# A change to a kernel

A Trainium2 kernel in Tile for eight cores. Each change is traced through the code before it is run; then its result is given, and at the end why.

## The inputs

From the reference program:

~~~python
kernel_name = 'mk_sandwich_d1_jaxref_r4_0ccf14'
_drawn_inputs = setup_float32
def setup_float32(seed: int=0):
    np.random.seed(seed)
    _w = jnp.asarray
    def _L0_attn_setup():
        import jax, jax.numpy as jnp
        import numpy as np
        HIDDEN = 256
        NUM_HEAD = 16
        HEAD_DIM = HIDDEN // NUM_HEAD
        B, S = (2, 512)
        key = jax.random.key(0)
        ks = jax.random.split(key, 9)
        std = 1.0 / np.sqrt(HIDDEN)
        x = jax.random.normal(ks[0], (B, S, HIDDEN), dtype=jnp.float32)
        Wq = jax.random.normal(ks[1], (HIDDEN, HIDDEN), dtype=jnp.float32) * std
        Wk = jax.random.normal(ks[2], (HIDDEN, HIDDEN), dtype=jnp.float32) * std
        Wv = jax.random.normal(ks[3], (HIDDEN, HIDDEN), dtype=jnp.float32) * std
        Wo = jax.random.normal(ks[4], (HIDDEN, HIDDEN), dtype=jnp.float32) * std
        bq = jax.random.normal(ks[5], (HIDDEN,), dtype=jnp.float32) * std
        bk = jax.random.normal(ks[6], (HIDDEN,), dtype=jnp.float32) * std
        bv = jax.random.normal(ks[7], (HIDDEN,), dtype=jnp.float32) * std
        bo = jax.random.normal(ks[8], (HIDDEN,), dtype=jnp.float32) * std
        return {'x': x, 'Wq': Wq, 'bq': bq, 'Wk': Wk, 'bk': bk, 'Wv': Wv, 'bv': bv, 'Wo': Wo, 'bo': bo}
    _L0_attn_in = _L0_attn_setup()
    def _L0_ffn_setup():
        import jax, jax.numpy as jnp
        import numpy as np
        HIDDEN = 256
        INTER = 1024
        key = jax.random.key(0)
        k1, k2, k3, k4, k5 = jax.random.split(key, 5)
        hidden_states = jax.random.normal(k1, (4, 512, HIDDEN), dtype=jnp.float32)
        W1 = jax.random.normal(k2, (HIDDEN, INTER), dtype=jnp.float32) * (1.0 / np.sqrt(HIDDEN))
        b1 = jax.random.normal(k3, (INTER,), dtype=jnp.float32) * 0.02
        W2 = jax.random.normal(k4, (INTER, HIDDEN), dtype=jnp.float32) * (1.0 / np.sqrt(INTER))
        b2 = jax.random.normal(k5, (HIDDEN,), dtype=jnp.float32) * 0.02
        return {'hidden_states': hidden_states, 'W1': W1, 'b1': b1, 'W2': W2, 'b2': b2}
    _L0_ffn_in = _L0_ffn_setup()
    _d = {'L0_attn_x': _L0_attn_in['x'], 'L0_attn_Wq': _L0_attn_in['Wq'], 'L0_attn_bq': _L0_attn_in['bq'], 'L0_attn_Wk': _L0_attn_in['Wk'], 'L0_attn_bk': _L0_attn_in['bk'], 'L0_attn_Wv': _L0_attn_in['Wv'], 'L0_attn_bv': _L0_attn_in['bv'], 'L0_attn_Wo': _L0_attn_in['Wo'], 'L0_attn_bo': _L0_attn_in['bo'], 'L0_ffn_W1': _L0_ffn_in['W1'], 'L0_ffn_b1': _L0_ffn_in['b1'], 'L0_ffn_W2': _L0_ffn_in['W2'], 'L0_ffn_b2': _L0_ffn_in['b2']}
    _x0 = _d['L0_attn_x']
    _d['L0_attn_x'] = jax.random.normal(jax.random.fold_in(jax.random.key(0), 1), (1, 4096, 256), dtype=_x0.dtype)
    del _x0
    return _d
def setup_float32(seed=0):
    import zlib
    import numpy as np
    out = dict(_drawn_inputs(seed))
    spreads = {}
    factors = {'L0_attn_bk': 8.0, 'L0_ffn_b1': 4.787, 'L0_ffn_b2': 3.454}
    for name, (base, spread) in spreads.items():
        noise = np.random.default_rng([zlib.crc32(name.encode()), seed]).standard_normal(out[name].shape)
        drawn = base * np.exp(spread * noise) if base else spread * noise
        out[name] = jnp.asarray(drawn.astype(out[name].dtype))
    for name, factor in factors.items():
        out[name] = (out[name] * factor).astype(out[name].dtype)
    return out
def setup_inputs():
    return {k: jnp.asarray(v).astype(jnp.bfloat16) for k, v in setup_float32(0).items()}
~~~

## The kernel

This version passes the check below.

~~~python
import numpy as np
import concourse.bass as bass
import concourse.tile as tile
from concourse import mybir
BF = mybir.dt.bfloat16
F32 = mybir.dt.float32
ALU = mybir.AluOpType
ACTF = mybir.ActivationFunctionType
NCH = 4
ORDER = [3, 0, 1, 2]
EPS = 1e-5
GROUPS = [list(range(8))]
def input_shard_spec():
    return {}
def _consts():
    import ml_dtypes
    ident = np.eye(128, dtype=np.float32).astype(ml_dtypes.bfloat16)
    p = np.arange(128)
    par = np.stack([(p // 16) % 2 == 0, (p // 16) % 2 == 1], 1).astype(np.float32).astype(ml_dtypes.bfloat16)
    di = np.arange(16)
    mask = np.stack([(8 * di[None, :] + r >= p[:, None]) for r in range(8)], 0)
    mask = mask.transpose(1, 0, 2).astype(np.float32).astype(ml_dtypes.bfloat16)
    return ident, par, mask
DIAG = [
    [(0, 0), (1, 0)],
    [(0, 1), (1, 1), (0, 6)],
    [(0, 2), (1, 2), (0, 4)],
    [(0, 3), (1, 3), (0, 5), (1, 5)],
]
DIAG_HALF = [(1, 4), (1, 6), (0, 7), (1, 7)]
def make_sets(c):
    banks = []
    full = [[(0, t, 0, 128), (1, t, 0, 128)] for t in range(8 * c)]
    diag = [[(b, 8 * c + e, 16 * e, 128 - 16 * e) for b, e in row] for row in [DIAG_HALF] + DIAG]
    for us in (full + diag[1:] + diag[:1] if c == ORDER[0] else diag + full):
        for j in range(4):
            banks.append((j, us, sum(2 * u[3] for u in us)))
    sets, cur = [], []
    for bk_ in banks:
        if len(cur) == 3 or (cur and cur[0][2] != bk_[2]):
            sets.append(cur)
            cur = []
        cur.append(bk_)
    sets.append(cur)
    return sets
def kernel(tc, ins, outs):
    nc = tc.nc
    x = ins["L0_attn_x"]
    out = outs[0]
    ident_np, par_np, mask_np = _consts()
    ident_d = nc.inline_tensor(ident_np, name="c_ident")
    par_d = nc.inline_tensor(par_np, name="c_par")
    mask_d = nc.inline_tensor(mask_np, name="c_mask")
    from contextlib import ExitStack
    with ExitStack() as st:
        cp = st.enter_context(tc.sbuf_pool(name="cp", bufs=1))
        wp = st.enter_context(tc.sbuf_pool(name="wp", bufs=2))
        pp = st.enter_context(tc.sbuf_pool(name="pp", bufs=10))
        ps = st.enter_context(tc.psum_pool(name="ps", bufs=1))
        st.enter_context(tc.manual_schedule())
        xf = x[0]
        xk_v = xf.rearrange("(g i p) d -> g p i d", i=4, p=128)
        xo_v = xf.rearrange("(g r p) d -> g p r d", r=8, p=128)
        xq_v = xf.rearrange("(c p r) d -> c p r d", p=128, r=8)
        xk = [cp.tile([128, 4, 256], BF, name=f"xk{g}") for g in range(2)]
        xo = cp.tile([128, 3, 256], BF, name="xo")
        xq = cp.tile([128, NCH, 256], BF, name="xq")
        ident = cp.tile([128, 128], BF, name="ident")
        wk = cp.tile([128, 2, 256], BF, name="wk")
        wq = cp.tile([128, 2, 256], BF, name="wq")
        wv = cp.tile([128, 2, 256], BF, name="wv")
        bk = cp.tile([128, 2], BF, name="bk")
        par = cp.tile([128, 2], BF, name="par")
        brow = cp.tile([128, 512], BF, name="brow")
        ones0 = cp.tile([128, 512], BF, name="ones0")
        bvB = cp.tile([128, 256], BF, name="bvB")
        mask = cp.tile([128, 16], BF, name="mask")
        epsT = cp.tile([128, 1], F32, name="epsT")
        neghalf = cp.tile([128, 8], F32, name="neghalf")
        scr = cp.tile([128, 2], F32, name="scr")
        c0 = ORDER[0]
        pidA = nc.scalar.partition_id()
        nc.sync.dma_start(out=xk[0][:, 0:1, :], in_=xk_v[0, :, 0:1, :])
        nc.sync.dma_start(out=xk[0][:, 1:4, :], in_=xk_v[0, :, 1:4, :])
        nc.scalar.dma_start(out=xq[:, c0, :].unsqueeze(1), in_=xq_v[c0, :, bass.ds(pidA, 1), :])
        nc.sync.dma_start(out=ident[:], in_=ident_d[:])
        nc.scalar.dma_start(out=xo[:, 0, :].unsqueeze(1), in_=xo_v[1, :, bass.ds(pidA, 1), :])
        nc.sync.dma_start(out=wk[:], in_=ins["L0_attn_Wk"].rearrange("(k p) n -> p k n", p=128))
        nc.sync.dma_start(out=wq[:], in_=ins["L0_attn_Wq"].rearrange("(k p) n -> p k n", p=128))
        nc.vector.memset(epsT[:], EPS)
        nc.vector.memset(brow[:], 0.0)
        nc.vector.memset(ones0[:], 0.0)
        nc.vector.memset(ones0[0:1, :], 1.0)
        nc.sync.dma_start(out=brow[0:1, 0:256], in_=ins["L0_attn_bk"][:].unsqueeze(0))
        nc.sync.dma_start(out=brow[0:1, 256:512], in_=ins["L0_attn_bq"][:].unsqueeze(0))
        nc.sync.dma_start(out=par[:], in_=par_d[:])
        nc.sync.dma_start(out=bk[:], in_=ins["L0_attn_bk"].rearrange("(b p) -> p b", p=128))
        nc.sync.dma_start(out=wv[:], in_=ins["L0_attn_Wv"].rearrange("(k p) n -> p k n", p=128))
        nc.sync.dma_start(out=bvB[:], in_=ins["L0_attn_bv"][:].partition_broadcast(128))
        nc.sync.dma_start(out=xk[1][:], in_=xk_v[1])
        pid = nc.sync.partition_id()
        for G in (1, 2):
            nc.sync.dma_start(out=xo[:, G, :].unsqueeze(1), in_=xo_v[G + 1, :, bass.ds(pid, 1), :])
        for c in ORDER[1:]:
            nc.sync.dma_start(out=xq[:, c, :].unsqueeze(1), in_=xq_v[c, :, bass.ds(pid, 1), :])
        nc.sync.dma_start(out=mask[:].unsqueeze(1), in_=mask_d[:, bass.ds(pid, 1), :])
        V = [cp.tile([128, 4, 16, 32], BF, name=f"V{g}") for g in range(2)]
        KT = [cp.tile([128, 2, 512], BF, name=f"KT{g}") for g in range(2)]
        KVo = [cp.tile([128, 768], BF, name=f"KVo{G}") for G in range(3)]
        KVg = [cp.tile([128, 8, 768], BF, name=f"KVg{G}") for G in range(3)]
        Y = [cp.tile([128, 256], BF, name=f"Y{c}") for c in range(NCH)]
        every = [cp.tile([128, 8, 256], BF, name=f"E{c}") for c in range(NCH)]
        OnT = [cp.tile([128, 16, 32], BF, name=f"OnT{i}") for i in range(2)]
        Qz = {c: cp.tile([128, 2, 2, 128], BF, name=f"Qz{c}") for c in range(NCH)}
        parf = cp.tile([128, 2], F32, name="parf")
        wo = cp.tile([128, 4, 256], BF, name="wo")
        w1 = cp.tile([128, 2, 1024], BF, name="w1")
        w2 = cp.tile([128, 8, 256], BF, name="w2")
        b1p = cp.tile([128, 1024], BF, name="b1p")
        b2p = cp.tile([128, 256], BF, name="b2p")
        def ktile(t, r, b):
            if t < 8:
                return KT[t // 4][r, b, (t % 4) * 128:(t % 4 + 1) * 128]
            return KVg[t // 8 - 1][r, t % 8, b * 128:(b + 1) * 128]
        def vtile(t, head):
            if t < 8:
                return V[t // 4][:, t % 4, head, :]
            return KVg[t // 8 - 1][:, t % 8, 256 + 32 * head:288 + 32 * head]
        def vo(G):
            return KVo[G][:, 256:768].rearrange("p (h d) -> p h d", d=32)
        cc = st.enter_context(tc.collective(
            replica_groups=GROUPS, shared_outs=[k[:] for k in KVg] + [e[:] for e in every], sems=3 + NCH))
        nc.gpsimd.memset(neghalf[:], -0.5)
        nc.gpsimd.memset(vo(0)[:, :, 16:32], 1.0)
        nc.gpsimd.memset(V[0][:, :, :, 16:32], 1.0)
        def rstd(mv, i0, n, tag):
            rs = wp.tile([128, n], F32, tag="rs" + tag, name="rs")
            nc.gpsimd.tensor_scalar(out=rs[:], in0=mv[:, i0:i0 + n, 1], scalar1=EPS, scalar2=None, op0=ALU.add)
            nc.gpsimd.tensor_tensor(out=rs[:], in0=rs[:], in1=neghalf[:, 0:n], op=ALU.pow)
            return rs
        def rstd_sqrt(mv, i0, n, tag):
            rs = wp.tile([128, n], F32, tag="rs" + tag, name="rs")
            nc.scalar.activation(rs[:], mv[:, i0:i0 + n, 1], ACTF.Sqrt, bias=epsT[:])
            return rs
        def bnst(stt, srcs, i0=0):
            for i, src in enumerate(srcs):
                nc.vector.bn_stats(stt[:, i0 + i, :], src)
        def bnag(mv, stt, n, i0=0):
            for i in range(n):
                nc.vector.bn_aggr(mv[:, i0 + i, :], stt[:, i0 + i, :])
        def stats(srcs, mv):
            stt = wp.tile([128, 4, 6], F32, tag="stt", bufs=4, name="stt")
            bnst(stt, srcs)
            bnag(mv, stt, len(srcs))
        def norm(out_, src, mv, rs, i):
            nc.vector.tensor_scalar(out=out_, in0=src, scalar1=mv[:, i, 0:1], scalar2=rs[:, i:i + 1],
                                    op0=ALU.subtract, op1=ALU.mult)
        def mbank():
            return ps.tile([128, 512], F32, tag="m", bufs=1, name="mbank")
        def transposes(dst, xn, n):
            for i in range(n):
                for k in range(2):
                    nc.tensor.transpose(dst[:, k, i * 128:(i + 1) * 128],
                                        xn[:, i, k * 128:(k + 1) * 128], ident[:])
        def vproj(pv, xT, i):
            for k in range(2):
                nc.tensor.matmul(pv, lhsT=xT[:, k, i * 128:(i + 1) * 128], rhs=wv[:, k, :],
                                 start=(k == 0), stop=(k == 1))
        def vevac(dst, pv):
            n = dst.shape[1] if len(dst.shape) == 4 else None
            bv = bvB[:].rearrange("p (h d) -> p h d", d=16)
            if n is None:
                nc.vector.tensor_tensor(out=dst, in0=pv.rearrange("p (h d) -> p h d", d=16), in1=bv, op=ALU.add)
            else:
                nc.vector.tensor_tensor(out=dst, in0=pv.rearrange("p i (h d) -> p i h d", d=16),
                                        in1=bv.unsqueeze(1).to_broadcast([128, n, 16, 16]), op=ALU.add)
        def kproj(pk, xT, b, n0, n):
            for k in range(2):
                nc.tensor.matmul(pk, lhsT=wk[:, k, b * 128:(b + 1) * 128], rhs=xT[:, k, n0:n0 + n],
                                 start=(k == 0), stop=(k == 1))
        def kprojb(pk, xT, n0, n):
            for b in range(2):
                for k in range(2):
                    nc.tensor.matmul(pk[:, b, :], lhsT=wk[:, k, b * 128:(b + 1) * 128], rhs=xT[:, k, n0:n0 + n],
                                     start=(k == 0), stop=False)
                nc.tensor.matmul(pk[:, b, :], lhsT=brow[:, b * 128:(b + 1) * 128], rhs=ones0[:, 0:n],
                                 start=False, stop=True)
        readyK, readyV, readyQ = set(), set(), set()
        def send(G):
            inc = cc.remote_dma_broadcast_einops(KVg[G][:], KVo[G][:], remote_sem=cc.sems[G], repeat="R p f -> S p R f")
            cc.wait_inc(cc.sems[G], inc, acquire=[KVg[G][:]])
            readyK.update(range(8 * G + 8, 8 * G + 16))
            readyV.update(range(8 * G + 8, 8 * G + 16))
        nc.scalar.activation(scr[:, 0:1], epsT[:], ACTF.Sqrt)
        warm = ps.tile([128, 512], F32, tag="o", bufs=1, name="warm")
        def warmup(n):
            for _ in range(n):
                nc.tensor.matmul(warm[:], lhsT=ones0[:, 0:128], rhs=ones0[:], start=True, stop=True)
        warmup(10)
        stA = wp.tile([128, 5, 6], F32, tag="stA", bufs=1, name="stA")
        mvA = wp.tile([128, 4, 2], F32, tag="mvA", bufs=1, name="mvA")
        mvQ = wp.tile([128, 1, 2], F32, tag="mvQ", bufs=1, name="mvQ")
        xnA = wp.tile([128, 2, 256], BF, tag="xnA", bufs=1, name="xnA")
        xnB = wp.tile([128, 3, 256], BF, tag="xnB", bufs=1, name="xnB")
        bnst(stA, [xk[0][:, i, :] for i in range(4)])
        bnag(mvA, stA, 4)
        rsA = rstd_sqrt(mvA, 0, 4, "A")
        nc.vector.bn_stats(stA[:, 4, :], xq[:, c0, :])
        nc.vector.bn_aggr(mvQ[:, 0, :], stA[:, 4, :])
        rsQ = rstd_sqrt(mvQ, 0, 1, "Q")
        nc.scalar.activation(scr[:, 1:2], rsQ[:], ACTF.Exp)
        nc.vector.reciprocal(rsA[:], rsA[:])
        norm(xnA[:, 0, :], xk[0][:, 0, :], mvA, rsA, 0)
        nc.vector.reciprocal(rsQ[:], rsQ[:])
        norm(xnA[:, 1, :], xq[:, c0, :], mvQ, rsQ, 0)
        norm(xnB[:, 0, :], xk[0][:, 1, :], mvA, rsA, 1)
        SA = ps.tile([128, 3, 512], F32, tag="s", bufs=2, name="SA")
        SB = ps.tile([128, 3, 512], F32, tag="s", bufs=2, name="SB")
        ptA = SA[:, 0, :].bitcast(BF)[:, 0:512].rearrange("p (k f) -> p k f", k=2)
        transposes(ptA, xnA, 2)
        xTA = wp.tile([128, 2, 256], BF, tag="xTA", bufs=1, name="xTA")
        nc.vector.tensor_copy(xTA[:], ptA)
        pkA = SA[:, 1, 0:256].rearrange("p (b f) -> p b f", b=2)
        pqA = SA[:, 2, 0:256].rearrange("p (b f) -> p b f", b=2)
        for b in range(2):
            for k in range(2):
                nc.tensor.matmul(pqA[:, b, :], lhsT=wq[:, k, b * 128:(b + 1) * 128], rhs=xTA[:, k, 128:256],
                                 start=(k == 0), stop=False)
            nc.tensor.matmul(pqA[:, b, :], lhsT=brow[:, 256 + b * 128:384 + b * 128], rhs=ones0[:, 0:128],
                             start=False, stop=True)
        kprojb(pkA, xTA, 0, 128)
        for i in (1, 2):
            norm(xnB[:, i, :], xk[0][:, 1 + i, :], mvA, rsA, 1 + i)
        nc.gpsimd.tensor_copy(parf[:], par[:])
        nc.scalar.activation(Qz[c0][:, 0, :, :], pqA, ACTF.Copy, scale=parf[:, 0:1])
        nc.vector.tensor_scalar(out=Qz[c0][:, 1, :, :], in0=pqA, scalar1=parf[:, 1:2], scalar2=None, op0=ALU.mult)
        nc.scalar.copy(KT[0][:, :, 0:128], pkA)
        readyK.add(0)
        readyQ.add(c0)
        def prologue_B():
            ptB = SB[:, 0, :].bitcast(BF)[:, 0:768].rearrange("p (k f) -> p k f", k=2)
            transposes(ptB, xnB, 3)
            xTB = wp.tile([128, 2, 384], BF, tag="xTB", bufs=1, name="xTB")
            nc.vector.tensor_copy(xTB[:], ptB)
            for b in range(2):
                kproj(SB[:, 1 + b, 0:384], xTB, b, 0, 384)
                nc.vector.tensor_scalar(out=KT[0][:, b, 128:512], in0=SB[:, 1 + b, 0:384], scalar1=bk[:, b:b + 1],
                                        scalar2=None, op0=ALU.add)
            readyK.update((1, 2, 3))
            return xTB
        def background(xTB):
            mvC = wp.tile([128, 5, 2], F32, tag="mvC", bufs=1, name="mvC")
            stC = wp.tile([128, 5, 6], F32, tag="stC", bufs=1, name="stC")
            xnC1 = wp.tile([128, 2, 256], BF, tag="xnC1", bufs=1, name="xnC1")
            xnC2 = wp.tile([128, 3, 256], BF, tag="xnC2", bufs=1, name="xnC2")
            src = [xo[:, 0, :]] + [xk[1][:, i, :] for i in range(4)]
            bnst(stC, src[0:2])
            bnag(mvC, stC, 2)
            rsC1 = rstd(mvC, 0, 2, "C1")
            bnst(stC, src[2:5], 2)
            bnag(mvC, stC, 3, 2)
            rsC2 = rstd(mvC, 2, 3, "C2")
            for i in range(2):
                norm(xnC1[:, i, :], src[i], mvC, rsC1, i)
            mbV = ps.tile([128, 512], F32, tag="o", bufs=1, name="mbV")
            pv = mbV[:].rearrange("p (i n) -> p i n", i=2)
            vproj(pv[:, 0, :], xTA, 0)
            vproj(pv[:, 1, :], xTB, 0)
            vevac(V[0][:, 0:2, :, 0:16], pv)
            readyV.update((0, 1))
            yield
            pt = mbank()[:].bitcast(BF)[:, 0:512].rearrange("p (k f) -> p k f", k=2)
            transposes(pt, xnC1, 2)
            xTC1 = wp.tile([128, 2, 256], BF, tag="xTC1", bufs=1, name="xTC1")
            nc.vector.tensor_copy(xTC1[:], pt)
            for i in range(3):
                nc.vector.tensor_scalar(out=xnC2[:, i, :], in0=src[2 + i], scalar1=mvC[:, 2 + i, 0:1],
                                        scalar2=rsC2[:, i:i + 1], op0=ALU.subtract, op1=ALU.mult)
            yield
            pkt = mbank()
            pk = pkt[:].rearrange("p (b f) -> p b f", b=2)
            kprojb(pk, xTC1, 0, 256)
            pvt = ps.tile([128, 512], F32, tag="o", bufs=1, name="pvt")
            pv = pvt[:].rearrange("p (i n) -> p i n", i=2)
            for i in range(2):
                vproj(pv[:, i, :], xTC1, i)
            nc.vector.tensor_copy(KVo[0][:, 0:256].rearrange("p (b f) -> p b f", b=2), pk[:, :, 0:128])
            vevac(vo(0)[:, :, 0:16], pv[:, 0, :])
            send(0)
            nc.vector.tensor_copy(KT[1][:, :, 0:128], pk[:, :, 128:256])
            readyK.add(4)
            nc.gpsimd.memset(V[1][:, :, :, 16:32], 1.0)
            pt = mbank()[:].bitcast(BF)[:, 0:768].rearrange("p (k f) -> p k f", k=2)
            transposes(pt, xnC2, 3)
            xTC2 = wp.tile([128, 2, 384], BF, tag="xTC2", bufs=1, name="xTC2")
            nc.vector.tensor_copy(xTC2[:], pt)
            yield
            pk = mbank()
            kproj(pk[:, 0:384], xTC2, 0, 0, 384)
            nc.vector.tensor_scalar(out=KT[1][:, 0, 128:512], in0=pk[:, 0:384], scalar1=bk[:, 0:1],
                                    scalar2=None, op0=ALU.add)
            pk = ps.tile([128, 512], F32, tag="o", bufs=1, name="pk2")
            kproj(pk[:, 0:384], xTC2, 1, 0, 384)
            vevac(V[1][:, 0, :, 0:16], pv[:, 1, :])
            readyV.add(4)
            nc.vector.tensor_scalar(out=KT[1][:, 1, 128:512], in0=pk[:, 0:384], scalar1=bk[:, 1:2],
                                    scalar2=None, op0=ALU.add)
            readyK.update((5, 6, 7))
            yield
            pv = mbank()[:].rearrange("p (i n) -> p i n", i=2)
            for i in range(2):
                vproj(pv[:, i, :], xTB, 1 + i)
            vevac(V[0][:, 2:4, :, 0:16], pv)
            readyV.update((2, 3))
            yield
            mvD = wp.tile([128, 2, 2], F32, tag="mvD", bufs=1, name="mvD")
            xnD = wp.tile([128, 2, 256], BF, tag="xnD", bufs=1, name="xnD")
            stats([xo[:, 1 + i, :] for i in range(2)], mvD)
            rsD = rstd(mvD, 0, 2, "D")
            yield
            pv = mbank()[:].rearrange("p (i n) -> p i n", i=2)
            for i in range(2):
                vproj(pv[:, i, :], xTC2, i)
            vevac(V[1][:, 1:3, :, 0:16], pv)
            readyV.update((5, 6))
            for G in (1, 2):
                nc.gpsimd.memset(vo(G)[:, :, 16:32], 1.0)
            for i in range(2):
                norm(xnD[:, i, :], xo[:, 1 + i, :], mvD, rsD, i)
            yield
            mb = mbank()
            pt = mb[:].bitcast(BF)[:, 0:512].rearrange("p (k f) -> p k f", k=2)
            transposes(pt, xnD, 2)
            xTD = wp.tile([128, 2, 256], BF, tag="xTD", bufs=1, name="xTD")
            vproj(mb[:, 256:512], xTC2, 2)
            nc.vector.tensor_copy(xTD[:], pt)
            vevac(V[1][:, 3, :, 0:16], mb[:, 256:512])
            readyV.add(7)
            yield
            pk = mbank()[:].rearrange("p (b f) -> p b f", b=2)
            for b in range(2):
                kproj(pk[:, b, :], xTD, b, 0, 256)
            for b in range(2):
                for G in (1, 2):
                    nc.vector.tensor_scalar(out=KVo[G][:, b * 128:(b + 1) * 128],
                                            in0=pk[:, b, (G - 1) * 128:G * 128], scalar1=bk[:, b:b + 1],
                                            scalar2=None, op0=ALU.add)
            yield
            pv = mbank()[:].rearrange("p (i n) -> p i n", i=2)
            for i in range(2):
                vproj(pv[:, i, :], xTD, i)
            for G in (1, 2):
                vevac(vo(G)[:, :, 0:16], pv[:, G - 1, :])
                send(G)
            yield
            late_loads()
            cs = ORDER[1:]
            mv = wp.tile([128, 3, 2], F32, tag="mvq", bufs=1, name="mvq")
            xn = wp.tile([128, 3, 256], BF, tag="xnq", bufs=1, name="xnq")
            stats([xq[:, c, :] for c in cs], mv)
            rs = rstd(mv, 0, 3, "q")
            yield
            for i, c in enumerate(cs):
                norm(xn[:, i, :], xq[:, c, :], mv, rs, i)
            yield
            pt = mbank()[:].bitcast(BF)[:, 0:768].rearrange("p (k f) -> p k f", k=2)
            transposes(pt, xn, 3)
            xT = wp.tile([128, 2, 384], BF, tag="xTq", bufs=1, name="xTq")
            nc.vector.tensor_copy(xT[:], pt)
            yield
            for b in range(2):
                pq = mbank()
                for k in range(2):
                    nc.tensor.matmul(pq[:, 0:384], lhsT=wq[:, k, b * 128:(b + 1) * 128], rhs=xT[:, k, :],
                                     start=(k == 0), stop=False)
                nc.tensor.matmul(pq[:, 0:384], lhsT=brow[:, 256 + b * 128:384 + b * 128], rhs=ones0[:, 0:384],
                                 start=False, stop=True)
                for i, c in enumerate(cs):
                    for q in range(2):
                        nc.vector.tensor_scalar(out=Qz[c][:, q, b, :], in0=pq[:, i * 128:(i + 1) * 128],
                                                scalar1=parf[:, q:q + 1], scalar2=None, op0=ALU.mult)
                yield
                yield
            readyQ.update(cs)
        def late_loads():
            nc.gpsimd.memset(wo[:], 0.0)
            for i in range(2):
                nc.gpsimd.memset(OnT[i][:, :, 16:32], 0.0)
                nc.gpsimd.memset(OnT[i][:, :, 16:17], 1.0)
            nc.gpsimd.memset(b1p[:], 0.0)
            nc.gpsimd.memset(b2p[:], 0.0)
            wo_v = ins["L0_attn_Wo"].rearrange("(b j q d) n -> j b d q n", b=2, j=4, q=2)
            for j in range(4):
                for b in range(2):
                    nc.sync.dma_start(out=wo[32 * j:32 * j + 16, 2 * b:2 * b + 2, :], in_=wo_v[j, b])
            nc.sync.dma_start(out=wo[16:17, 0, :], in_=ins["L0_attn_bo"][:].unsqueeze(0))
            nc.sync.dma_start(out=w1[:], in_=ins["L0_ffn_W1"].rearrange("(k p) n -> p k n", p=128))
            nc.sync.dma_start(out=w2[:], in_=ins["L0_ffn_W2"].rearrange("(k p) n -> p k n", p=128))
            nc.sync.dma_start(out=b1p[0:1, :], in_=ins["L0_ffn_b1"][:].unsqueeze(0))
            nc.sync.dma_start(out=b2p[0:1, :], in_=ins["L0_ffn_b2"][:].unsqueeze(0))
        def scores(c, s):
            S = ps.tile([128, 3, 512], F32, tag="s", bufs=2, name="S")
            offs = [0] * len(s)
            nu = max(len(us) for _, us, _ in s)
            assert c in readyQ
            for k in range(nu):
                for i, (j, us, _) in enumerate(s):
                    if k >= len(us):
                        continue
                    b, t, q0, w = us[k]
                    assert t in readyK, t
                    r = slice(32 * j, 32 * j + 32)
                    nc.tensor.matmul(
                        S[:, i, offs[i]:offs[i] + 2 * w],
                        lhsT=ktile(t, r, b),
                        rhs=Qz[c][r, :, b, q0:q0 + w],
                        start=True, stop=True, tile_position=(32 * j, 0))
                    offs[i] += 2 * w
            return S
        def exps(c, s, S):
            w = s[0][2]
            P = pp.tile([128, 3, 512], BF, tag="P", name="P")
            nc.scalar.activation(P[:, 0:len(s), 0:w], S[:, 0:len(s), 0:w], ACTF.Exp, scale=0.25)
            i = 0
            while i < len(s):
                us = s[i][1]
                n = 1
                while i + n < len(s) and s[i + n][1] == us:
                    n += 1
                off = 0
                runs = []
                for b, t, q0, w_ in us:
                    if t < 8 * c:
                        off += 2 * w_
                        continue
                    if runs and runs[-1][2] == w_:
                        runs[-1][1] += 2
                    else:
                        runs.append([off, 2, w_])
                    off += 2 * w_
                for o, cnt, w_ in runs:
                    ap = P[:, i:i + n, o:o + cnt * w_].rearrange("p n (m w) -> p n m w", w=w_)[:, :, :, 0:16]
                    nc.vector.tensor_tensor(
                        out=ap, in0=ap,
                        in1=mask[:].unsqueeze(1).unsqueeze(1).to_broadcast([128, n, cnt, 16]),
                        op=ALU.mult)
                i += n
            return P
        OTs, started = {}, set()
        def pv_row(c, row, last):
            if c not in OTs:
                OTs[c] = ps.tile([128, 4, 128], F32, tag="o", bufs=1, name="OT")
            OT = OTs[c]
            off = 0
            for b, t, q0, w in row[0][2]:
                assert t in readyV, t
                for q in range(2):
                    for j, (P, i, us) in enumerate(row):
                        nc.tensor.matmul(
                            OT[32 * j:32 * j + 32, 2 * b + q, q0:q0 + w],
                            lhsT=vtile(t, 8 * b + 2 * j + q),
                            rhs=P[:, i, off + q * w:off + (q + 1) * w],
                            start=((c, j) not in started), stop=last,
                            tile_position=(0, 32 * j), skip_group_check=True)
                        started.add((c, j))
                off += 2 * w
        nfront = [0]
        def front(c, OT):
            ot = wp.tile([128, 16, 32], F32, tag="ot", name="ot")
            nc.vector.transpose(out=ot[:].rearrange("p b d -> p (b d)"), in_=OT[:].rearrange("p g q -> p (g q)"))
            rc = wp.tile([128, 16], F32, tag="rc", name="rc")
            nc.vector.reciprocal(rc[:], ot[:, :, 16])
            onT = OnT[nfront[0] % 2]
            nfront[0] += 1
            nc.vector.tensor_tensor(out=onT[:, :, 0:16], in0=ot[:, :, 0:16],
                                    in1=rc[:].unsqueeze(2).to_broadcast([128, 16, 16]), op=ALU.mult)
            On = wp.tile([128, 4, 128], BF, tag="On", name="On")
            nc.vector.transpose(out=On[:].rearrange("p g q -> p (g q)"), in_=onT[:].rearrange("p b d -> p (b d)"))
            return On
        def epilogue_gen(c, On, tail):
            if tail:
                S1 = ps.tile([128, 3, 512], F32, tag="s", bufs=2, name="S1")
                S2 = ps.tile([128, 3, 512], F32, tag="s", bufs=2, name="S2")
                wm = mbank()
                tb = {"a": S1[:, 0, :], "t": S1[:, 1, :], "f0": S2[:, 0, :], "f1": S2[:, 1, :], "g": S2[:, 2, :]}
                def bank(name):
                    return tb[name]
                def warm_(n):
                    for _ in range(n):
                        nc.tensor.matmul(wm[:], lhsT=ones0[:, 0:128], rhs=ones0[:], start=True, stop=True)
                nc.scalar.activation(scr[:, 0:1], epsT[:], ACTF.Sqrt)
            else:
                def bank(name):
                    return mbank()[:]
                def warm_(n):
                    pass
            def rs_of(mv):
                if not tail:
                    return rstd(mv, 0, 1, "e")
                return rstd_sqrt(mv, 0, 1, "e")
            def rs_fin(rs):
                if tail:
                    nc.vector.reciprocal(rs[:], rs[:])
            def ln_res(p, res, out_):
                mv = wp.tile([128, 1, 2], F32, tag="mve", name="mve")
                stats([p], mv)
                rs = rs_of(mv)
                pm = wp.tile([128, 256], F32, tag="pm", name="pm")
                nc.vector.tensor_scalar(out=pm[:], in0=p, scalar1=mv[:, 0, 0:1], scalar2=None, op0=ALU.subtract)
                rs_fin(rs)
                nc.vector.scalar_tensor_tensor(out=out_, in0=pm[:], scalar=rs[:, 0:1], in1=res,
                                               op0=ALU.mult, op1=ALU.add)
            warm_(8)
            yield
            yield
            pa = bank("a")[:, 0:256]
            for g in range(4):
                nc.tensor.matmul(pa, lhsT=On[:, g, :], rhs=wo[:, g, :], start=(g == 0), stop=(g == 3))
            x1 = wp.tile([128, 256], F32, tag="x1", name="x1")
            ln_res(pa, xq[:, c, :], x1[:])
            mv = wp.tile([128, 1, 2], F32, tag="mve", name="mve")
            stats([x1[:]], mv)
            rs = rs_of(mv)
            rs_fin(rs)
            hn = wp.tile([128, 1, 256], BF, tag="hn", name="hn")
            norm(hn[:, 0, :], x1[:], mv, rs, 0)
            warm_(11)
            for _ in range(4):
                yield
            pt = bank("t").bitcast(BF)[:, 0:256].rearrange("p (k f) -> p k f", k=2)
            transposes(pt, hn, 1)
            hT = wp.tile([128, 2, 128], BF, tag="hT", name="hT")
            nc.vector.tensor_copy(hT[:], pt)
            if not tail:
                yield
                yield
            a1 = wp.tile([128, 8, 128], BF, tag="a1", name="a1")
            pfs = {}
            def ffn1_bias(h):
                pfs[h] = bank(f"f{h}").rearrange("p (m q) -> p m q", q=128)
                for m in range(4):
                    mm = 4 * h + m
                    nc.tensor.matmul(pfs[h][:, m, :], lhsT=b1p[:, mm * 128:(mm + 1) * 128], rhs=ones0[:, 0:128],
                                     start=(m == 0), stop=False, skip_group_check=True)
            if tail:
                ffn1_bias(0)
                ffn1_bias(1)
            for h in range(2):
                if not tail:
                    ffn1_bias(h)
                pf = pfs[h]
                for m in range(4):
                    mm = 4 * h + m
                    for k in range(2):
                        nc.tensor.matmul(pf[:, m, :], lhsT=w1[:, k, mm * 128:(mm + 1) * 128],
                                         rhs=hT[:, k, :], start=False, stop=(m == 3 and k == 1),
                                         skip_group_check=True)
                    if m == 1 and not tail:
                        yield
                    if m % 2 == 1:
                        if tail and m == 1:
                            nc.scalar.activation(a1[:, mm - 1:mm + 1, :], pf[:, m - 1:m + 1, :], ACTF.Relu)
                        elif tail:
                            nc.vector.tensor_scalar(out=a1[:, mm - 1:mm + 1, :], in0=pf[:, m - 1:m + 1, :],
                                                    scalar1=0.0, scalar2=None, op0=ALU.max)
                if not tail:
                    nc.vector.tensor_scalar(out=a1[:, 4 * h:4 * h + 4, :], in0=pf, scalar1=0.0, scalar2=None,
                                            op0=ALU.max)
                    yield
            pg = bank("g")[:, 0:256]
            nc.tensor.matmul(pg, lhsT=ones0[:, 0:128], rhs=b2p[:], start=True, stop=False)
            for m in range(8):
                nc.tensor.matmul(pg, lhsT=a1[:, m, :], rhs=w2[:, m, :], start=False, stop=(m == 7))
                if m == 3:
                    yield
            ln_res(pg, x1[:], Y[c][:])
            inc = cc.remote_dma_broadcast_einops(every[c][:], Y[c][:], remote_sem=cc.sems[3 + c],
                                                 repeat="R p f -> S p R f")
            cc.wait_inc(cc.sems[3 + c], inc, acquire=[every[c][:]])
            nc.sync.dma_start(
                out=out[0].rearrange("(c p r) d -> c p r d", p=128, r=8)[c], in_=every[c][:])
            yield
        allsets = []
        for c in ORDER:
            L = make_sets(c)
            allsets += [(c, s, i == len(L) - 1) for i, s in enumerate(L)]
        N = len(allsets)
        S = {0: scores(allsets[0][0], allsets[0][1])}
        xTB = prologue_B()
        bgs = [background(xTB)]
        banks, rows = [], []
        hold = -1
        def bg_step():
            while bgs:
                try:
                    next(bgs[0])
                    return
                except StopIteration:
                    bgs.pop(0)
        for n in range(N):
            c, s, last = allsets[n]
            if n + 1 < N:
                c1, s1, _ = allsets[n + 1]
                while c1 not in readyQ or any(u[1] not in readyK for b_ in s1 for u in b_[1]):
                    print("forced", n)
                    bg_step()
                S[n + 1] = scores(c1, s1)
            P = exps(c, s, S.pop(n))
            avail = 0
            for i, r_ in enumerate(rows):
                if r_[3] + (1 if any(u[3] < 128 or u[1] >= 8 * r_[0] for u in r_[1][0][2]) else 0) < n:
                    avail = i + 1
                else:
                    break
            for i, (j, us, _) in enumerate(s):
                banks.append((P, i, us))
                if len(banks) == 4:
                    rows.append((c, banks, last and i == len(s) - 1, n))
                    banks = []
            bg_step()
            if n == N - 1:
                avail = len(rows)
            if n >= hold and (avail >= 3 or n == N - 1 or (avail and rows[avail - 1][2])):
                for _ in range(avail):
                    c_, row, last_, _ = rows.pop(0)
                    while any(u[1] not in readyV for u in row[0][2]):
                        print("forcedV", n)
                        bg_step()
                    pv_row(c_, row, last_)
                    if last_:
                        bgs.append(epilogue_gen(c_, front(c_, OTs[c_]), n == N - 1))
                        hold = n + 2
                        break
        while bgs:
            bg_step()
~~~

## The check

Each version is built for the chip and then run in the instruction-level simulator with its race detector on. The run must end, and the outputs must be finite and agree with the reference within bounds. A version can fail by a data race, a semaphore race, a deadlock, NaN or inf, wrong values, a read of memory that it has not written, or a refusal by the build. The simulator fills memory that was never written with NaN and refuses most reads of bytes that still belong to an earlier tile. Tile gives a tile its slot at its first write; tiles of one tag take their slots in the order in which the code first writes them, while other ready work may be reordered; a deadlock over slots is found when the kernel is built.

## Change 1, to the kernel above

~~~diff
--- before.py
+++ after.py
@@ -116,6 +116,7 @@
         wo = cp.tile([128, 4, 256], BF, name="wo")
         w1 = cp.tile([128, 2, 1024], BF, name="w1")
         w2 = cp.tile([128, 8, 256], BF, name="w2")
+        zeros = cp.tile([128, 32], BF, name="zeros")
         b1p = cp.tile([128, 1024], BF, name="b1p")
         b2p = cp.tile([128, 256], BF, name="b2p")
         def ktile(t, r, b):
@@ -133,6 +134,17 @@
         nc.gpsimd.memset(neghalf[:], -0.5)
         nc.gpsimd.memset(vo(0)[:, :, 16:32], 1.0)
         nc.gpsimd.memset(V[0][:, :, :, 16:32], 1.0)
+        nc.gpsimd.memset(b1p[:], 0.0)
+        nc.gpsimd.memset(wo[:], 0.0)
+        nc.gpsimd.tensor_copy(parf[:], par[:])
+        nc.gpsimd.memset(V[1][:, :, :, 16:32], 1.0)
+        for G in (1, 2):
+            nc.gpsimd.memset(vo(G)[:, :, 16:32], 1.0)
+        for i in range(2):
+            nc.gpsimd.memset(OnT[i][:, :, 16:32], 0.0)
+            nc.gpsimd.memset(OnT[i][:, :, 16:17], 1.0)
+        nc.gpsimd.memset(b2p[:], 0.0)
+        nc.gpsimd.memset(zeros[:], 0.0)
         def rstd(mv, i0, n, tag):
             rs = wp.tile([128, n], F32, tag="rs" + tag, name="rs")
             nc.gpsimd.tensor_scalar(out=rs[:], in0=mv[:, i0:i0 + n, 1], scalar1=EPS, scalar2=None, op0=ALU.add)
@@ -208,7 +220,7 @@
         nc.vector.bn_stats(stA[:, 4, :], xq[:, c0, :])
         nc.vector.bn_aggr(mvQ[:, 0, :], stA[:, 4, :])
         rsQ = rstd_sqrt(mvQ, 0, 1, "Q")
-        nc.scalar.activation(scr[:, 1:2], rsQ[:], ACTF.Exp)
+        nc.scalar.activation(scr[:, 1:2], epsT[:], ACTF.Exp)
         nc.vector.reciprocal(rsA[:], rsA[:])
         norm(xnA[:, 0, :], xk[0][:, 0, :], mvA, rsA, 0)
         nc.vector.reciprocal(rsQ[:], rsQ[:])
@@ -218,6 +230,7 @@
         SB = ps.tile([128, 3, 512], F32, tag="s", bufs=2, name="SB")
         ptA = SA[:, 0, :].bitcast(BF)[:, 0:512].rearrange("p (k f) -> p k f", k=2)
         transposes(ptA, xnA, 2)
+        warmup(2)
         xTA = wp.tile([128, 2, 256], BF, tag="xTA", bufs=1, name="xTA")
         nc.vector.tensor_copy(xTA[:], ptA)
         pkA = SA[:, 1, 0:256].rearrange("p (b f) -> p b f", b=2)
@@ -229,17 +242,17 @@
             nc.tensor.matmul(pqA[:, b, :], lhsT=brow[:, 256 + b * 128:384 + b * 128], rhs=ones0[:, 0:128],
                              start=False, stop=True)
         kprojb(pkA, xTA, 0, 128)
+        ptB = SB[:, 0, :].bitcast(BF)[:, 0:768].rearrange("p (k f) -> p k f", k=2)
+        transposes(ptB, xnB, 3)
+        warmup(1)
         for i in (1, 2):
             norm(xnB[:, i, :], xk[0][:, 1 + i, :], mvA, rsA, 1 + i)
-        nc.gpsimd.tensor_copy(parf[:], par[:])
         nc.scalar.activation(Qz[c0][:, 0, :, :], pqA, ACTF.Copy, scale=parf[:, 0:1])
         nc.vector.tensor_scalar(out=Qz[c0][:, 1, :, :], in0=pqA, scalar1=parf[:, 1:2], scalar2=None, op0=ALU.mult)
         nc.scalar.copy(KT[0][:, :, 0:128], pkA)
         readyK.add(0)
         readyQ.add(c0)
         def prologue_B():
-            ptB = SB[:, 0, :].bitcast(BF)[:, 0:768].rearrange("p (k f) -> p k f", k=2)
-            transposes(ptB, xnB, 3)
             xTB = wp.tile([128, 2, 384], BF, tag="xTB", bufs=1, name="xTB")
             nc.vector.tensor_copy(xTB[:], ptB)
             for b in range(2):
@@ -289,7 +302,6 @@
             send(0)
             nc.vector.tensor_copy(KT[1][:, :, 0:128], pk[:, :, 128:256])
             readyK.add(4)
-            nc.gpsimd.memset(V[1][:, :, :, 16:32], 1.0)
             pt = mbank()[:].bitcast(BF)[:, 0:768].rearrange("p (k f) -> p k f", k=2)
             transposes(pt, xnC2, 3)
             xTC2 = wp.tile([128, 2, 384], BF, tag="xTC2", bufs=1, name="xTC2")
@@ -323,8 +335,6 @@
                 vproj(pv[:, i, :], xTC2, i)
             vevac(V[1][:, 1:3, :, 0:16], pv)
             readyV.update((5, 6))
-            for G in (1, 2):
-                nc.gpsimd.memset(vo(G)[:, :, 16:32], 1.0)
             for i in range(2):
                 norm(xnD[:, i, :], xo[:, 1 + i, :], mvD, rsD, i)
             yield
@@ -383,12 +393,6 @@
                 yield
             readyQ.update(cs)
         def late_loads():
-            nc.gpsimd.memset(wo[:], 0.0)
-            for i in range(2):
-                nc.gpsimd.memset(OnT[i][:, :, 16:32], 0.0)
-                nc.gpsimd.memset(OnT[i][:, :, 16:17], 1.0)
-            nc.gpsimd.memset(b1p[:], 0.0)
-            nc.gpsimd.memset(b2p[:], 0.0)
             wo_v = ins["L0_attn_Wo"].rearrange("(b j q d) n -> j b d q n", b=2, j=4, q=2)
             for j in range(4):
                 for b in range(2):
@@ -452,6 +456,10 @@
                 OTs[c] = ps.tile([128, 4, 128], F32, tag="o", bufs=1, name="OT")
             OT = OTs[c]
             off = 0
+            if (c, 0) in started:
+                for _ in range(1):
+                    nc.tensor.matmul(OT[0:32, :, :].rearrange("p g q -> p (g q)"), lhsT=zeros[:], rhs=ones0[:],
+                                     start=False, stop=False, tile_position=(0, 0), skip_group_check=True)
             for b, t, q0, w in row[0][2]:
                 assert t in readyV, t
                 for q in range(2):
@@ -482,7 +490,9 @@
                 S1 = ps.tile([128, 3, 512], F32, tag="s", bufs=2, name="S1")
                 S2 = ps.tile([128, 3, 512], F32, tag="s", bufs=2, name="S2")
                 wm = mbank()
-                tb = {"a": S1[:, 0, :], "t": S1[:, 1, :], "f0": S2[:, 0, :], "f1": S2[:, 1, :], "g": S2[:, 2, :]}
+                S3 = ps.tile([128, 512], F32, tag="o", bufs=1, name="S3")
+                tb = {"a": S1[:, 0, :], "t": S1[:, 1, :], "f0": S1[:, 2, :], "f1": S2[:, 0, :], "f2": S2[:, 1, :],
+                      "f3": S2[:, 2, :], "g": S3[:]}
                 def bank(name):
                     return tb[name]
                 def warm_(n):
@@ -510,7 +520,7 @@
                 rs_fin(rs)
                 nc.vector.scalar_tensor_tensor(out=out_, in0=pm[:], scalar=rs[:, 0:1], in1=res,
                                                op0=ALU.mult, op1=ALU.add)
-            warm_(8)
+            warm_(6)
             yield
             yield
             pa = bank("a")[:, 0:256]
@@ -535,37 +545,36 @@
                 yield
                 yield
             a1 = wp.tile([128, 8, 128], BF, tag="a1", name="a1")
+            nq = 4 if tail else 2
+            mq = 8 // nq
             pfs = {}
             def ffn1_bias(h):
-                pfs[h] = bank(f"f{h}").rearrange("p (m q) -> p m q", q=128)
-                for m in range(4):
-                    mm = 4 * h + m
+                pfs[h] = bank(f"f{h}")[:, 0:mq * 128].rearrange("p (m q) -> p m q", q=128)
+                for m in range(mq):
+                    mm = mq * h + m
                     nc.tensor.matmul(pfs[h][:, m, :], lhsT=b1p[:, mm * 128:(mm + 1) * 128], rhs=ones0[:, 0:128],
                                      start=(m == 0), stop=False, skip_group_check=True)
             if tail:
-                ffn1_bias(0)
-                ffn1_bias(1)
-            for h in range(2):
+                for h in range(nq):
+                    ffn1_bias(h)
+            for h in range(nq):
                 if not tail:
                     ffn1_bias(h)
                 pf = pfs[h]
-                for m in range(4):
-                    mm = 4 * h + m
+                for m in range(mq):
+                    mm = mq * h + m
                     for k in range(2):
                         nc.tensor.matmul(pf[:, m, :], lhsT=w1[:, k, mm * 128:(mm + 1) * 128],
-                                         rhs=hT[:, k, :], start=False, stop=(m == 3 and k == 1),
+                                         rhs=hT[:, k, :], start=False, stop=(m == mq - 1 and k == 1),
                                          skip_group_check=True)
                     if m == 1 and not tail:
                         yield
-                    if m % 2 == 1:
-                        if tail and m == 1:
-                            nc.scalar.activation(a1[:, mm - 1:mm + 1, :], pf[:, m - 1:m + 1, :], ACTF.Relu)
-                        elif tail:
-                            nc.vector.tensor_scalar(out=a1[:, mm - 1:mm + 1, :], in0=pf[:, m - 1:m + 1, :],
-                                                    scalar1=0.0, scalar2=None, op0=ALU.max)
+                dst = a1[:, mq * h:mq * (h + 1), :]
+                if tail and h % 2 == 0:
+                    nc.scalar.activation(dst, pf, ACTF.Relu)
+                else:
+                    nc.vector.tensor_scalar(out=dst, in0=pf, scalar1=0.0, scalar2=None, op0=ALU.max)
                 if not tail:
-                    nc.vector.tensor_scalar(out=a1[:, 4 * h:4 * h + 4, :], in0=pf, scalar1=0.0, scalar2=None,
-                                            op0=ALU.max)
                     yield
             pg = bank("g")[:, 0:256]
             nc.tensor.matmul(pg, lhsT=ones0[:, 0:128], rhs=b2p[:], start=True, stop=False)
@@ -620,8 +629,9 @@
             bg_step()
             if n == N - 1:
                 avail = len(rows)
-            if n >= hold and (avail >= 3 or n == N - 1 or (avail and rows[avail - 1][2])):
-                for _ in range(avail):
+            if n >= hold:
+                take = avail if n == N - 1 else min(avail, 1 if len(rows) < 5 else 2)
+                for _ in range(take):
                     c_, row, last_, _ = rows.pop(0)
                     while any(u[1] not in readyV for u in row[0][2]):
                         print("forcedV", n)
~~~

### Trace

1. The diff, in order.
 - New tile `zeros` [128,32] bf16 in `cp`.
 - GpSimd memsets of `b1p`, `wo`, `V[1]`, `vo(1)`, `vo(2)`, `OnT`, `b2p`, `zeros`, and the copy into `parf`, move up beside the first memsets.
 - The dummy Exp reads `epsT` instead of `rsQ`.
 - `warmup(2)` follows `transposes(ptA, xnA, 2)`.
 - `ptB` and `transposes(ptB, xnB, 3)` leave `prologue_B` and stand before the norms of `xnB` 1 and 2; `warmup(1)` follows.
 - The old memsets are removed.
 - `pv_row` gains a zero matmul into `OT[0:32]`.
 - The tail epilogue gains `S3` (tag "o") and banks f0 to f3; FFN1 goes in quarters there.
 - `warm_(8)` becomes 6.
 - The main loop replaces `avail >= 3` by `take`, one or two rows per trip.

2. Moved memsets. Do any now overwrite data? `wo`, `b1p` and `b2p` are filled by DMA in `late_loads()`, later in the code. `V[1]` and `vo(G)` take ones only in columns 16:32, while `vevac` writes 0:16. `OnT` columns 16:32 are not touched by `front`, which writes `onT[:, :, 0:16]`. `parf` copies `par`, whose DMA is emitted earlier. All of them are ordered by tile dependencies. `mask` and the rest are unaffected.

3. Dummy Exp: `epsT` is memset earlier and `scr[:, 1:2]` has no reader. Closed.

4. Extra warm matmuls write `warm` (tag "o"). The next "o" tile is `mbV`, first written in `background`, after both calls. Closed.

5. `transposes(ptB, xnB, 3)`: who has written `xnB` by then? Before it stands only `norm(xnB[:, 0, :], xk[0][:, 0+1, :], mvA, rsA, 1)`. The loop `for i in (1, 2): norm(xnB[:, i, :], ...)` now follows the transposes. `transposes` with n=3 reads `xn[:, i, ...]` for i = 0, 1, 2. Tile takes dependencies in code order, so the norms of 1 and 2 become writes-after-read and must wait for the transposes. `xnB` is a bufs=1 tile of its own tag, with no earlier contents. So slices 1 and 2 are read unwritten: NaN fill goes into `ptB`, which feeds `xTB` and K tiles 1 to 3. This is a certain fault if the kernel runs.

6. Zero matmul: `lhsT=zeros[:]` is [128,32], `rhs=ones0[:]` [128,512], output [32,512] fp32, one bank, column tile 0. It runs only when `(c, 0) in started`, so after the group's `start=True` in quadrant 0. By the Trainium skill's PSUM page a matmul without `first_mm` adds where the bit is set and overwrites where it is clear; columns not yet written get 0 with the bit set, and later products add to it. `zeros` is memset. Values are unharmed.

7. Tail: `S3` is first written at `pg`, after `front` has read the last OT. a1 quarters: mq=2, h=0..3, covering `2h:2h+2`, so 8 in all. Each `f` bank takes 256 columns. Non-tail: nq=2, mq=4, as formerly. Closed.

8. Main loop. When does the first `pv_row` come, and what is its place among the "o" tiles? For c=3, `make_sets` puts `full` first: bank k has t = k//4, width 512, three banks per set.
 - n=0: banks 0-2; `bg_step` runs segment 1: `mbV` (tag "o"), readyV {0,1}.
 - n=1: banks 3-5; row 0 (t=0) completes with r_[3]=1; segment 2.
 - n=2: `avail` is computed: row 0 has u[3]=128 and t=0 < 24, so 1 + 0 < 2 and avail=1. Then `bg_step` runs segment 3: `pvt` (tag "o") is written, `vevac(vo(0)...)` reads half, then yield. Now `n >= hold` (hold = -1), and `take = min(1, 1) = 1`. V tile 0 is ready, so `pv_row(3, row, False)` runs and `OTs[c] = ps.tile(... tag="o", bufs=1, name="OT")` gets its first write.
 - n=3: segment 4: `pk = ps.tile([128, 512], F32, tag="o", bufs=1, name="pk2")`, and `kproj` writes it.

 Under the old condition avail first reaches 3 at n=4 (rows complete at n=1, 2, 3), so OT came after `pk2`.

9. Does a forced step bring segment 4 forward? Scores for set n+1 at n=2 need banks 9-11, t=2, which is in readyK since `prologue_B`. No forced step occurs, and row 0 needs only t=0 in readyV. The order pvt, OT, pk2 stands.

10. Follow the slots. Tag "o" has one slot, and first writes follow code order. `pk2` therefore waits for OT's release. OT's last accessor is `nc.vector.transpose(out=ot..., in_=OT...)` in `front`, after every row of c=3. Those rows include t=5, 6, 7 (and 24 to 31 afterwards). P for t=5, b=1 needs scores from `KT[1][r, 1, 128:256]`, which is written by `KT[1][:, 1, 128:512]` from `pk[:, 0:384]` of `pk2`. So pk2 waits for OT, OT for its row t=5, that row for P, P for KT[1], and KT[1] for pk2. These are data and slot edges, so no reordering of other ready work breaks the ring. A second ring exists if PE keeps code order: OT waits for `vevac(V[1][:, 0, ...], pv[:, 1, :])`, which on VectorE follows a tensor_scalar reading a later `kproj`.

11. P pool: pending rows stay at a handful, under ten P tiles. Nothing further there.

12. Weighing: two certain faults. The unwritten read of `xnB` would show only when the simulator runs. The slot ring over tag "o" (OT between `pvt` and `pk2`) is found when the kernel is built, so it is met first. The forecast is a deadlock at build.

Verdict before the run: it deadlocks (chance of passing: 2 in 100).

### Result

The version deadlocked.

~~~text
concourse.bass_interp.DeadlockException: Deadlock detected!
Tile OT_379 (needed by I-380, InstMatmult from kernel.py::467) is waiting for a slot of tag 'o' of pool 'ps' (bufs=1); all of that tag's slots are held by pvt_360.
If the tiles on a line above must be live at the same time, raise bufs= for their tag or give some of them another tag.
Core 0, ins I-381, InstMatmult from kernel.py::467 deadlocked waiting for instruction I-380, InstMatmult from kernel.py::467 to start in instruction I-381
Core 0, ins I-382, InstMatmult from kernel.py::467 deadlocked waiting for instruction I-380, InstMatmult from kernel.py::467 to start in instruction I-382
Core 0, ins I-384, InstMatmult from kernel.py::467 deadlocked waiting for instruction I-382, InstMatmult from kernels/tile_own_2
~~~

## Trying a fix

Steps 8 to 10: `OT_379`, first written by I-380 at n=2, wants the "o" slot that `pvt_360` holds; the second ring of step 10 closes it. The message is cut at "kernels/tile_own_2". OT must follow `pk2`. Step 5 names the other fault, the unwritten `xnB` slices.

~~~diff
--- before.py
+++ after.py
@@ -243,9 +243,9 @@
                              start=False, stop=True)
         kprojb(pkA, xTA, 0, 128)
+        for i in (1, 2):
+            norm(xnB[:, i, :], xk[0][:, 1 + i, :], mvA, rsA, 1 + i)
         ptB = SB[:, 0, :].bitcast(BF)[:, 0:768].rearrange("p (k f) -> p k f", k=2)
         transposes(ptB, xnB, 3)
         warmup(1)
-        for i in (1, 2):
-            norm(xnB[:, i, :], xk[0][:, 1 + i, :], mvA, rsA, 1 + i)
         nc.scalar.activation(Qz[c0][:, 0, :, :], pqA, ACTF.Copy, scale=parf[:, 0:1])
         nc.vector.tensor_scalar(out=Qz[c0][:, 1, :, :], in0=pqA, scalar1=parf[:, 1:2], scalar2=None, op0=ALU.mult)
@@ -599,5 +599,5 @@
         bgs = [background(xTB)]
         banks, rows = [], []
-        hold = -1
+        hold = 3
         def bg_step():
             while bgs:
~~~

With `hold = 3` the fourth segment of `background` runs before the first `pv_row`, so the "o" order is pvt, pk2, OT, and pk2's readers stand earlier in code. All three `xnB` slices are written before their transposes. One more trip without a row leaves three rows pending, well under ten P tiles. The moved SB now takes its slot before the first S, whose wait on SA needs nothing later. The untested zero matmul and tail banks carry the remaining risk. Chance of passing: 87 in 100.

The patched version passed the check.

The run confirms that the patched version builds and passes; it was not run on a chip. The two hunks ran together, so neither is proven alone. By the code each removes its own fault. Three slices of `xnB` are written before they are read, and `OT` follows `pk2`. What is given up is the row that the change emitted at n=2; the first `pv_row` now comes at n=3, still before the old condition's n=4.

## Why change 1 failed

Tag "o" has one slot, and its first writes follow code order, so a tile's first write must not be queued ahead of what the previous tile's last reader waits for. Here `OT`'s first matmul waits for `vevac(V[1][:, 0, :, 0:16], pv[:, 1, :])`, the last reader of `pvt`; on VectorE that stands behind the `tensor_scalar` that reads the fourth segment's first `kproj`, and that `kproj` stands behind `OT`'s matmul on TensorE. The former `avail >= 3` protected these lines, since it first held at n=4. For `xnB` the rule is that a read sees only writes emitted before it; the norms formerly preceded the transposes.

On a chip. The build stops while the instructions are being ordered, so no program exists and nothing reaches a chip.

The trace in hindsight. The forecast was right. Steps 8 and 10 decided it.

Step 1 is false in "one or two rows per trip": `take` can be 0, and on the last trip it is all of `avail`. Step 10 put the `pk2` ring first and left the reported one conditional, "if PE keeps code order"; the message bears out that second ring. The `pk2` ring follows from the code but is not named by the message.

Step 5's read of unwritten `xnB` is sound by the code, but no run showed it, since the build stopped first and the patched version has the norms before the transposes again. Its "K tiles 1 to 3" is false: slice 0 of `xnB` is written before the transposes, and it alone feeds K tile 1. Slices 1 and 2 feed K tiles 2 and 3, and through `vproj(pv[:, i, :], xTB, 1 + i)` V tiles 2 and 3.

To carry over. When a change emits consumers earlier in an interleaved schedule, list the first writes of each tag in the new code order, and check that neither the last reader of the tile whose slot is needed nor anything that this reader waits for is queued behind the new tile's first write.
